# A change to a kernel

A Trainium2 kernel in raw Bass. Each change is traced through the code before it is run; then its result is given, and at the end why.

## The inputs

From the reference program:

~~~python
kernel_name = 'mk_adaln_ffn_d1_seqx_r4_66b874'
~~~

The reference program's inputs, by name, type and shape:

~~~text
x: float32 [4, 512, 512]
cond_2048: float32 [4, 512]
L0_cond_W_emb: float32 [512, 1024]
L0_cond_b_emb: float32 [1024]
L0_cond_g_norm: float32 [512]
L0_cond_W_qkv: float32 [512, 1536]
L0_cond_g_q: float32 [32]
L0_cond_g_k: float32 [32]
L0_cond_W_out: float32 [512, 512]
L0_ffn_ln1_w: float32 [512]
L0_ffn_ln2_w: float32 [512]
L0_ffn_kv_d_w: float32 [512, 128]
L0_ffn_q_d_w: float32 [512, 128]
L0_ffn_k_u_w: float32 [128, 256]
L0_ffn_v_u_w: float32 [128, 512]
L0_ffn_q_u_w: float32 [128, 256]
L0_ffn_rope_k_w: float32 [512, 256]
L0_ffn_rope_q_w: float32 [128, 256]
L0_ffn_o_w: float32 [512, 512]
L0_ffn_sh_gate: float32 [512, 256]
L0_ffn_sh_up: float32 [512, 256]
L0_ffn_sh_down: float32 [256, 512]
L0_ffn_r_gate: float32 [7, 512, 256]
L0_ffn_r_up: float32 [7, 512, 256]
L0_ffn_r_down: float32 [7, 256, 512]
L0_ffn_router_w: float32 [512, 7]
L0_ffn_router_b: float32 [7]
~~~

## The kernel

This version passes the check below. Parts that the changes do not touch are left out, as marked.

~~~python
from contextlib import ExitStack
import math
import numpy as np
import concourse.bass as bass
from concourse import mybir
F32 = mybir.dt.float32
F32R = mybir.dt.float32r
I32 = mybir.dt.int32
ALU = mybir.AluOpType
ACT = mybir.ActivationFunctionType
AX = mybir.AxisListType
P = 128
B, S, D = 4, 512, 512
NT, NC = S // P, D // P
H, DH = 16, 32
RD = DH // 2
LAT = 128
INNER = 256
NE, NR = 8, 7
NI = INNER // P
HPG, NG = P // DH, H * DH // P
SCALE = float(DH) ** -0.5
SCALING = 8.0
EPS_COND, EPS_FFN = 1e-6, 1e-5
NEG = -1e30
MAGIC = 0x5F3759DF
XSTACK = 3 * DH
NSTK = 8
VW = DH + 1
NPR = H // 2
HALF = P // 2
OW = HALF + VW
STEPS_P = 2 * NT
NB = 2 * B
STEPS_H = H * NT
NSTEPS = NB * STEPS_H
LEAD = 14
LAG = 2
GROUP = 4
NX = 2 * GROUP
def phase(k):
    return 1 if k < B else 2
def normalize(j):
    return ([("square", j, t) for t in range(NT)], [("norm", j, n) for n in range(4)], [("scale", j, t) for t in range(NT)])
def before_heads(j):
    keys = [key for part in normalize(j) for key in part] + [("x", j, c) for c in range(NC)]
    for n in range(2 * NT):
        keys += [("qk", j, n)] + ([("hsum", j, n - 1)] if n else [])
    keys += [("hsum", j, 2 * NT - 1)] + [("v", j, t) for t in range(NT)] + [("hnorm", j, n) for n in range(4)]
    for g in range(2):
        keys += [("hscale", j, g, c) for c in "kq"] + [("turn", j, g, c) for c in "kq"]
    return keys
def beside_heads(k):
    i, j, after, at = k - 1, k + 1, k + 2, {}
    def put(steps, keys):
        for m, key in zip(steps, keys):
            at.setdefault(m, []).append(key)
    each = lambda kind, b, n: [(kind, b, x) for x in range(n)]
    turns = lambda b, g: [("turn", b, g, c) for c in "kq"]
    hscales = lambda b, g: [("hscale", b, g, c) for c in "kq"]
    last = j == NB
    if i >= 0:
        put((4,), [("back", i, NPR - 1)])
        put((6,), [("turn_o", i, NC - 1)])
        put((9, 11, 13, 15) if last else (23, 27, 31, 35) if phase(i) == 1 and k < B else (25, 29, 33, 37), each("out", i, NT))
        if phase(i) == 2:
            put((10, 12, 14, 16) if last else (26, 30, 34, 38), each("square2", i, NT))
            put((17, 18, 19, 20) if last else (39, 40, 41, 42), each("norm2", i, 4))
            put((21, 21, 22, 22) if last else (44, 45, 46, 47), each("scale2", i, NT))
            put((23, 25, 27, 29) if last else (49, 51, 53, 55), each("x2", i, NC))
            put((31, 33) if last else (57, 59), each("router", i, 2))
    if k == 0:
        square, norm, scale = normalize(j)
        put((4, 5, 6, 7), square)
        put((8, 8, 9, 9), norm)
        put((10, 10, 11, 11), scale)
        for g, m in ((2, 1), (3, 9)):
            put((m, m + 1), hscales(0, g))
            put((m + 3, m + 5), turns(0, g))
    if j < NB:
        put((12, 13, 15, 16) if k == 0 else (0, 1, 2, 3), each("x", j, NC))
    if j < NB and phase(j) == 1:
        for n, m in enumerate((17, 18, 20, 21, 23, 24, 26, 27) if k == 0 else (3, 5, 7, 11, 13, 15, 19, 21)):
            put((m, m + 2), [("qk", j, n), ("hsum", j, n)])
        put((30, 31, 32, 33) if k == 0 else (24, 25, 26, 27), each("hnorm", j, 4))
        put((26, 30, 33, 39) if k == B - 2 else (39, 47, 55, 61), each("v", j, NT))
        for g in range(NG):
            late = 3 if k == 0 and g == 0 else 0
            put((28, 29) if g == 0 and k else (33, 34) if g == 0 else (30 + 8 * g, 31 + 8 * g), hscales(j, g))
            put((32 + 8 * g + late, 34 + 8 * g + late), turns(j, g))
    elif j < NB:
        put((5, 7), [("kv_d", j), ("q_d", j)])
        for n in range(2 * NT):
            put((9 + 2 * n, 10 + 2 * n), [("qk", j, n), ("rope", j, n)])
        put((27, 31, 35, 39), each("v", j, NT))
        for g in range(NG):
            put((32 + 8 * g, 34 + 8 * g), turns(j, g))
    if after < NB:
        square, norm, scale = normalize(after)
        put((40, 41, 42, 43), square)
        put((44, 45, 46, 47), norm)
        put((51, 52, 53, 54), scale)
    for p in range(NPR - 1):
        put((STEPS_P * p + 12,), [("back", k, p)])
    put((22, 38, 54) if last else (38, 46, 54), each("turn_o", k, NC - 1))
    if k == 0:
        put(range(40, 40 + NC), [("wo1", n) for n in range(NC)])
    if k == B - 2:
        put(range(57, 64), [("w2", n) for n in range(7)])
    if k == B:
        put(range(51, 55), [("wo2", n) for n in range(4)])
    if last:
        put(range(40, 40 + NC + NI), [("ws", n) for n in range(NC + NI)])
    return at
FIRST = before_heads(0)
BESIDE = [beside_heads(k) for k in range(NB)]
LAST = NB - 1
AFTER = [("back", LAST, NPR - 1), ("turn_o", LAST, NC - 1)] + [("out", LAST, t) for t in range(NT)]
AFTER += [("square2", LAST, t) for t in range(NT)] + [("x2", LAST, c) for c in range(NC)] + [("router", LAST, n) for n in range(2)]
def head_step(M):
    k, m = divmod(M, STEPS_H)
    p, n = divmod(m, STEPS_P)
    return k, 2 * p + n % 2, n // 2
def max_turn(M):
    p, m = divmod(M + LEAD - STEPS_P - 1, STEPS_P)
    return p if m == 0 and 0 < p < NB * NPR else None
def loads_at(m):
    if m % STEPS_P:
        return ()
    q = m // STEPS_P + 3
    return (q // NPR, q % NPR),
def pair_done(M):
    m = M - (STEPS_P - 1) - LAG - 1
    return m // STEPS_P if m >= 0 and m % STEPS_P == 0 else None
IN_ORDER = list(FIRST) + [("max", 0)]
for M_ in range(NSTEPS):
    IN_ORDER += [("max", max_turn(M_))] if max_turn(M_) else []
    IN_ORDER += BESIDE[M_ // STEPS_H].get(M_ % STEPS_H, [])
IN_ORDER += AFTER
def numbered(kinds):
    return {key: n for n, key in enumerate(x for x in IN_ORDER if kinds(x))}
RING_NO = numbered(lambda x: x[0] in ("max", "x", "qk", "v", "turn", "kv_d", "q_d", "back", "turn_o", "out", "x2", "router"))
VALUE_NO = numbered(lambda x: x[0] in ("x", "turn") and x[1] < B and x[-1] != "k")
HI_NO = numbered(lambda x: x[0] in ("kv_d", "q_d", "turn_o", "x2") or x[0] in ("x", "turn") and x not in VALUE_NO)
NV = len(VALUE_NO)
NSHARED = B * NT
NROUTED = (2 * B * S - NR) // P + NR
NTILES = NSHARED + NROUTED
EARLY = 12
ROUTED = range(EARLY, EARLY + NROUTED)
SPARE = P
def shared_no(i):
    return i if i < EARLY else i - NROUTED
LAST_EXPERT = NR - 1
EXPERT_ORDER = (0, 1, 3, 2, 4, 5, 6)
SMALL_AT, TILES_AT, TILES_SIZE = 1152, 8160, 24576
WEIGHTS_AT, SBUF_END = TILES_AT + TILES_SIZE, 229344
class Ring:
    def __init__(self, name, sem, banks, no=None):
        self.banks, self.n, self.no = banks, len(banks), no
        self.full = [sem(f"{name}_full{i}") for i in range(self.n)]
        self.free = [sem(f"{name}_free{i}") for i in range(self.n)]
    def item(self, m):
        return self.no[m] if self.no else m
    def bank(self, m):
        return self.banks[self.item(m) % self.n]
    def wait_free(self, eng, m):
        m = self.item(m)
        if m >= self.n:
            eng.wait_ge(self.free[m % self.n], m // self.n)
    def wait_full(self, eng, m):
        m = self.item(m)
        eng.wait_ge(self.full[m % self.n], m // self.n + 1)
    def wait_read(self, eng, m):
        m = self.item(m)
        eng.wait_ge(self.free[m % self.n], m // self.n + 1)
    def filled(self, ins, m):
        ins.then_inc(self.full[self.item(m) % self.n], 1)
    def cleared(self, ins, m):
        ins.then_inc(self.free[self.item(m) % self.n], 1)
def build(nc, x_d, cond_d, wemb_d, bemb_d, gnorm_d, wqkv_d, gq_d, gk_d, wout_d, ln1_d, ln2_d, kvd_d,
          qd_d, ku_d, vu_d, qu_d, rk_d, rq_d, ow_d, gate_d, up_d, down_d, rw_d, rb_d, cos_d, sin_d,
          out_d):
    dram = lambda name, shape: nc.dram_tensor(name, shape, F32, kind="Internal").ap()
# ... lines 185 to 189 left out
    with ExitStack() as ctx:
        sem = lambda name: ctx.enter_context(nc.semaphore(name))
        psum = ctx.enter_context(nc.psum_tensor("psum", [P, 8, 512], F32))
        at = lambda name, where, shape, dt=F32: nc.alloc_sbuf_tensor_at(name, shape, dt, offset=where)
        class Strip:
            def __init__(self, where):
                self.where = where
            def __call__(self, name, shape, dt=F32):
                t = at(name, self.where, shape, dt)
                self.where += -(-math.prod(shape[1:]) * 4 // 32) * 32
                return t
# ... lines 201 to 226 left out
        xth, xtl = tiles("tile_x_hi", [P, 2, NC, P], F32R), tiles("tile_x_lo", [P, 2, NC, P], F32R)
        hth, htl = tiles("tile_h_hi", [P, 2, NI, P], F32R), tiles("tile_h_lo", [P, 2, NI, P], F32R)
        sg, hv = tiles("tile_gate", [P, 2, INNER]), tiles("tile_h", [P, 2, INNER])
        yb = tiles("tile_y", [P, 2, D])
# ... lines 231 to 262 left out
        last_ = Strip(WEIGHTS_AT)
        esh, esl = last_("shared_hi", [P, NC + NI, 512], F32R), last_("shared_lo", [P, NC + NI, 512], F32R)
        es_raw = at("shared_raw", WEIGHTS_AT + 4 * (NC + NI) * 512, [P, NC + NI, 512])
        erh, erl = last_("routed_hi", [P, NR, NC + NI, 512], F32R), last_("routed_lo", [P, NR, NC + NI, 512], F32R)
        ew_size = 4 * (NC + NI) * 512
        er_lo_at = last_.where - NR * ew_size
        ew_raw = [at(f"expert{e}_raw", er_lo_at + e * ew_size, [P, NC + NI, 512]) for e in range(NR)]
        assert rest.where <= last_.where <= SBUF_END
        apart = Strip(er_lo_at - ew_size)
# ... lines 272 to 332 left out
        XB, GB, HB, YB = (4, 5), (2, 3), 6, 7
        X2_SLOT, ROUTER_SLOT, UPTO_SLOT, COUNT_SLOT, TABLE_SLOT = 1, (2, 3), 4, 5, (6, 7)
        STEP_COUNTED, STEP_TABLE = 28, (50, 61)
        SPLIT = [(s, e, h) for e, at_ in zip(EXPERT_ORDER, ((0, 1), (1, 2), (3, 4), (5, 5), (6, 7), (8, 9), (10, 10)))
                 for h, s in enumerate(at_)]
        CONSTANTS, MEMORY = 8, 4
        def before(key, kind):
            return sum(x[0] == kind for x in IN_ORDER[:IN_ORDER.index(key)])
        W2_D, W2_KU, W2_Q, W2_VU = 0, 2048, 2304, 2816
        W2_CUT = [(n * 512, 512) for n in range(6)] + [(3072, 256)]
        def wait_stack(eng, p):
            eng.wait_ge(stack_ld[p % 4], 96 * (p // 4 + 1))
        block = ctx.enter_context(nc.Block())
        @block.sync
        def _(sp):
            def split_no(j, g):
                return NG * j + g + 1
            def store_k(j, g):
                ring.wait_read(sp, ("turn", j, g, "k"))
                if j:
                    for a in range(2):
                        wait_stack(sp, NPR * (j - 1) + 2 * g + a)
                sp.dma_start(split_s[g][:, 2:4], split[:, 2:4, :].bitcast(F32)).then_inc(k_st, 16)
            def store_q(j, g):
                if j < B:
                    sp.wait_ge(v_lo, VALUE_NO["turn", j, g, "q"] + 1)
                else:
                    ring.wait_read(sp, ("turn", j, g, "q"))
                sp.dma_start(split_s[g][:, 0:2], split[:, 0:2, :].bitcast(F32)).then_inc(q_st, 16)
            def load_pair(k, q):
                p = NPR * k + q
                if p >= 4:
                    sk.wait_full(sp, STEPS_P * (p - 4) + STEPS_P - 1)
                src = split_s[q // 2].rearrange("(h p) c t -> p c h t", p=DH)
                heads, at_ = slice(q % 2 * 2, q % 2 * 2 + 2), p % 4 * 2
                for n, (stored, parts) in enumerate(((k_st, (2, 2, 3)), (q_st, (0, 1, 0)))):
                    sp.wait_ge(stored, 16 * split_no(k, q // 2))
                    for role, c in enumerate(parts):
                        sp.dma_start(stack[DH * role:DH * role + DH, 1 - n, at_:at_ + 2, :].bitcast(F32),
                                     src[:, c, heads, :]).then_inc(stack_ld[p % 4], 16)
            def place_rows(p):
                ring.wait_read(sp, ("max", p))
                at_ = p % 4 * 2
                sp.dma_start(stack[XSTACK:XSTACK + 1, 0, at_:at_ + 2, :].bitcast(F32).rearrange("a h (t c) -> a (h t) c", c=P),
                             mrow[DH * (p % 2):DH * (p % 2) + 2 * NT, :].bitcast(F32)).then_inc(rows_ld[p % 2], 16)
            def load_x(j):
                if j:
                    ring.wait_full(sp, ("x", j - 1, NC - 1))
                if j < B:
                    src = x_d[j].rearrange("(t p) n -> p t n", p=P)
                else:
                    src = x1_s[j - B]
                    sp.wait_ge(y1_st, 16 * (j - B + 1))
                sp.dma_start(xt[:, :, :], src).then_inc(x_ld, 16)
            def store_x1(i):
                for t in (NT - 2, NT - 1):
                    ring.wait_read(sp, ("out", i, t))
                sp.dma_start(x1_s[i], yt[:, :, :]).then_inc(y1_st, 16)
            def load_residuals(i):
                if i > B:
                    ring.wait_full(sp, ("x2", i - 1, NC - 1))
                    sp.wait_ge(x2_st, 16 * (i - B))
                    sp.wait_ge(acc_st, 16 * (i - B))
                else:
                    sp.wait_ge(y1_st, 16 * B)
                sp.dma_start(yt[:, :, :], x_d[i - B].rearrange("(t p) n -> p t n", p=P)).then_inc(r_ld, 16)
                sp.dma_start(res[:, :, :], x1_s[i - B]).then_inc(r_ld, 16)
            def store_acc(i):
                sp.wait_ge(acc_ok, NT * (i - B + 1))
                sp.dma_start(by_batch(acc_s)[i - B], yt[:, :, :]).then_inc(acc_st, 16)
            def store_x2(i):
                sp.wait_ge(h_n, NT * (i - B + 1))
                sp.dma_start(by_batch(x2_s)[i - B], res[:, :, :]).then_inc(x2_st, 16)
            sp.dma_start(vrow[0:16, :], cond_d.rearrange("b (c p) -> (b c) p", p=P)).then_inc(v_ld, 16)
            for row, rows, src in ((16, 8, bemb_d), (24, 4, gnorm_d), (28, 4, ln1_d)):
                sp.dma_start(vrow[row:row + rows, :], src.rearrange("(c p) -> c p", p=P)).then_inc(v_ld, 16)
            for row, src in ((32, gq_d), (33, gk_d)):
                sp.dma_start(vrow[row:row + 1, :].rearrange("a (h d) -> a h d", d=DH),
                             src.rearrange("(a d) -> a d", a=1).unsqueeze(1).broadcast_to([1, HPG, DH])).then_inc(v_ld, 16)
            load_x(0)
            for n in range(2):
                sp.dma_start(wemb[:, 2 * n:2 * n + 2, :],
                             wemb_d.rearrange("(k p) n -> p k n", p=P)[:, 2 * n:2 * n + 2]).then_inc(wemb_ld, 16)
            for c in range(NC):
                sp.dma_start(w1_raw[:, c, :], wqkv_d[c * P:(c + 1) * P, :]).then_inc(w1_ld[c // 2], 16)
            sp.dma_start(rope[:, 0], cos_d.rearrange("(t p) r -> p t r", p=P)).then_inc(v2_ld, 16)
            sp.dma_start(rope[:, 1], sin_d.rearrange("(t p) r -> p t r", p=P)).then_inc(v2_ld, 16)
            sp.dma_start(rwt[:, :, 0:NR], rw_d.rearrange("(c p) e -> p c e", p=P)).then_inc(v2_ld, 16)
            sp.dma_start(rb[:, 0:NR], rb_d.rearrange("(a e) -> a e", a=1).broadcast_to([P, NR])).then_inc(v2_ld, 16)
            sp.dma_start(o1_raw[:, :, :], wout_d.rearrange("(c p) n -> p c n", p=P)).then_inc(o1_ld, 16)
            sp.wait_ge(c_ok, CONSTANTS)
            for t_ in (acc_s, x2_s):
                sp.dma_start(t_[B * S:, :], oh[:, 0, :].bitcast(F32)).then_inc(spare_set, 16)
            for g in range(2):
                store_k(0, g)
                store_q(0, g)
                for a in range(2):
                    load_pair(0, 2 * g + a)
            load_x(1)
            place_rows(0)
            for k in range(NB):
                i, j = k - 1, k + 1
                for m in range(STEPS_H):
                    if max_turn(k * STEPS_H + m) is not None:
                        place_rows(max_turn(k * STEPS_H + m))
                    if i >= B and m == (0 if k == LAST else 12):
                        load_residuals(i)
                    for next_, q in loads_at(m):
                        if k + next_ < NB and (k or m):
                            load_pair(k + next_, q)
                    if m == (20 if k == 0 else 4) and k + 2 < NB:
                        load_x(k + 2)
                    if i >= 0 and phase(i) == 1 and m == 44:
                        store_x1(i)
                    if i >= 0 and phase(i) == 2 and m == (20 if k == LAST else 44):
                        store_acc(i)
                    if i >= 0 and phase(i) == 2 and m == (28 if k == LAST else 52):
                        store_x2(i)
                    for key in BESIDE[k].get(m, ()):
                        if key[0] == "turn":
                            {"k": store_k, "q": store_q}[key[3]](*key[1:3])
                    if k == B - 2 and m == 44:
                        ring.wait_full(sp, ("v", B - 1, NT - 1))
                        fc = lambda w: w.rearrange("(c p) n -> p c n", p=P)
                        for to, width, src in ((0, 128, kvd_d), (128, 128, qd_d), (256, 256, rk_d)):
                            sp.dma_start(w2_raw[:, 0:2048].rearrange("p (c n) -> p c n", c=NC)[:, :, to:to + width],
                                         fc(src)).then_inc(w2_ld, 16)
                        for to, width, src in ((W2_KU, 256, ku_d), (W2_Q, 256, qu_d), (W2_Q + 256, 256, rq_d),
                                               (W2_VU, 512, vu_d)):
                            sp.dma_start(w2_raw[:, to:to + width], src).then_inc(w2_ld, 16)
                    if k == B and m == 44:
                        ring.wait_full(sp, ("out", B - 1, NT - 1))
                        sp.dma_start(o2_raw[:, :, :], ow_d.rearrange("(c p) n -> p c n", p=P)).then_inc(o2_ld, 16)
                        sp.dma_start(ln2row[:, :], ln2_d.rearrange("(a n) -> a n", a=1).broadcast_to([P, D])).then_inc(o2_ld, 16)
                    if k == NB - 1 and m == 36:
                        ring.wait_full(sp, ("v", LAST, NT - 1))
                        for to, src in ((0, gate_d), (INNER, up_d)):
                            sp.dma_start(es_raw[:, 0:NC, to:to + INNER],
                                         src[0].rearrange("(c p) i -> p c i", p=P)).then_inc(es_ld, 16)
                        sp.dma_start(es_raw[:, NC:, :], down_d[0].rearrange("(c p) i -> p c i", p=P)).then_inc(es_ld, 16)
            load_residuals(LAST)
            def load_rows(i):
                u = shared_no(i)
                if i >= 2:
                    sp.wait_ge(t_mm, i - 1)
                sp.dma_start(xg[:, i % 2, :], x2_s[u * P:(u + 1) * P, :]).then_inc(xg_ld[i % 2], 16)
            def load_acc(i):
                u = shared_no(i)
                if i in (ROUTED.stop, ROUTED.stop + 1):
                    for q in range(2):
                        sp.wait_ge(y_added[q], 16 * (NROUTED // 2))
                elif i >= 2:
                    sp.wait_ge(y_st[i % 2], 16 * (u // 2))
                sp.dma_start(yb[:, i % 2, :], acc_s[u * P:(u + 1) * P, :]).then_inc(acc_ld[i % 2], 16)
            def store(i):
                u = shared_no(i)
                sp.wait_ge(y_out, i + 1)
                sp.dma_start((acc_s if i < EARLY else out_rows)[u * P:(u + 1) * P, :], yb[:, i % 2, :])\
                    .then_inc(y_st[i % 2], 16)
            for i in range(2):
                sp.wait_ge(x2_st, 16 * (B - 1))
                load_rows(i)
            sp.wait_ge(pv_mm, NSTEPS)
            sp.wait_ge(acc_st, 16 * (B - 1))
            for i in range(2):
                load_acc(i)
            for i in range(2, 4):
                load_rows(i)
            store_acc(LAST)
            for s in range(EARLY):
                if s + 4 < EARLY:
                    load_rows(s + 4)
                if 2 <= s + 1 < EARLY:
                    load_acc(s + 1)
                store(s)
                if s == 0:
                    store_x2(LAST)
            late = range(ROUTED.stop, NTILES)
            for i in late:
# ... lines 512 to 522 left out
        def _(pe):
            def three(out, lhs, rhs):
                n = len(lhs)
                for i, ((ah, al), (bh, bl)) in enumerate(zip(lhs, rhs)):
                    nc.tensor.matmul(out, ah, bh, start=(i == 0), stop=False)
                    nc.tensor.matmul(out, al, bh, start=False, stop=False)
                    last = nc.tensor.matmul(out, ah, bl, start=False, stop=(i == n - 1))
                return last
            def turn(key, src):
                ring.wait_free(pe, key)
                for t in range(NT):
                    last = nc.tensor.transpose(psum[:, ring.bank(key), t * P:(t + 1) * P], src(t), ident[:, :])
                ring.filled(last, key)
            def product(key, lhs, rhs):
                ring.wait_free(pe, key)
                n = rhs[0][0].shape[-1]
                ring.filled(three(psum[:, ring.bank(key), 0:n], lhs, rhs), key)
            def chans():
                return [(xh[:, c, :], xl[:, c, :]) for c in range(NC)]
            def tokens(t):
                return [(xh[:, c, t * P:(t + 1) * P], xl[:, c, t * P:(t + 1) * P]) for c in range(NC)]
            def o_tokens(t):
                return [(oh[:, c, t * P:(t + 1) * P], ol[:, c, t * P:(t + 1) * P]) for c in range(NC)]
            def w1(at_, n):
                return [(w1h[:, c, at_:at_ + n], w1l[:, c, at_:at_ + n]) for c in range(NC)]
            def w2(at_, n):
                return w2h[:, at_:at_ + n], w2l[:, at_:at_ + n]
            def w2d(at_, n):
                return [w2(W2_D + c * 512 + at_, n) for c in range(NC)]
            def latent(n, t):
                return kqh[:, n, t * P:(t + 1) * P], kql[:, n, t * P:(t + 1) * P]
            def beside(key):
                kind, j, *at_ = key
                if kind == "x":
                    c, = at_
                    if c == 0:
                        pe.wait_ge(x_n, NT * (j + 1))
                    turn(key, lambda t: xt[:, t, c * P:(c + 1) * P])
                elif kind == "kv_d":
                    for c in (NC - 2, NC - 1):
                        ring.wait_read(pe, ("x", j, c))
                    if j == B:
                        pe.wait_ge(w2_lo, len(W2_CUT))
                    product(key, w2d(0, P), chans())
                elif kind == "q_d":
                    product(key, w2d(P, P), chans())
                elif kind == "qk":
# ... lines 570 to 576 left out
                    elif c == 0:
                        if t == 0:
                            for x in ("kv_d", "q_d"):
                                ring.wait_read(pe, (x, j))
                        product(key, [latent(1, t)], [w2(W2_Q, 512)])
# ... lines 582 to 585 left out
                elif kind == "v":
# ... lines 587 to 589 left out
                    else:
                        product(key, [latent(0, t)], [w2(W2_VU, 512)])
                elif kind == "turn":
                    g, c = at_
                    if j < B:
                        pe.wait_ge(h_sc, 2 * NG * j + 2 * g + (1 if c == "k" else 2))
                    elif g == 0 and c == "k":
                        pe.wait_ge(rot_add, 2 * NT * (j - B + 1))
                    col = (D if c == "k" else 0) + g * P
                    turn(key, lambda t: qk[:, t, col:col + P])
                elif kind == "back":
                    p, = at_
                    o.wait_read(pe, NPR * j + p)
                    ring.wait_free(pe, key)
                    for t in range(NT):
                        last = nc.tensor.transpose(psum[:, ring.bank(key), t * P:t * P + OW],
                                                   ev[0:OW, p % 2, t * P:(t + 1) * P], ident[0:OW, 0:OW])
                    ring.filled(last, key)
                elif kind == "turn_o":
                    c, = at_
                    for p in (2 * c, 2 * c + 1):
                        ring.wait_read(pe, ("back", j, p))
                    turn(key, lambda t: oc[:, c % 2, t, :])
                elif kind == "out":
                    t, = at_
                    if t == 0:
                        for c in (NC - 2, NC - 1):
                            ring.wait_read(pe, ("turn_o", j, c))
                        if j == 0:
                            pe.wait_ge(o1_lo, NC)
# ... lines 620 to 622 left out
                    product(key, o_tokens(t), [(wo[:, c, :], wl_[:, c, :]) for c in range(NC)])
                elif kind == "x2":
                    c, = at_
                    if c == 0:
                        pe.wait_ge(h_n, NT * (j - B + 1))
                    turn(key, lambda t: res[:, t, c * P:(c + 1) * P])
                elif kind == "router":
                    if at_[0] == 0:
                        for c in (NC - 2, NC - 1):
                            ring.wait_read(pe, ("x2", j, c))
                        if j == B:
                            pe.wait_ge(rw_lo, 1)
                        ring.wait_free(pe, key)
                        last = three(psum[0:NE, ring.bank(key), :], [(rwh[:, c, :], rwl[:, c, :]) for c in range(NC)], chans())
                    else:
                        ring.wait_read(pe, ("router", j, 0))
                        ring.wait_free(pe, key)
                        for t in range(NT):
# ... lines 641 to 643 left out
            def scores(M):
                k, h, t = head_step(M)
                if M % STEPS_P == 0:
                    wait_stack(pe, M // STEPS_P)
                sq.wait_free(pe, M)
                causal = phase(k) == 2
                n = (t + 1) * P if causal else S
                bank = sq.bank(M)
# ... lines 652 to 657 left out
            def turn_max(p):
                key = ("max", p)
                ring.wait_free(pe, key)
                for m in (STEPS_P - 2, STEPS_P - 1):
                    sq.wait_read(pe, STEPS_P * p + m)
                ring.filled(nc.tensor.transpose(psum[0:2 * NT, ring.bank(key), 0:P], nmax[:, p % 2, :], ident[:, :]), key)
            def scores_t(M):
                k, h, t = head_step(M)
                if M % STEPS_P == 0:
                    p = M // STEPS_P
                    pe.wait_ge(rows_ld[p % 2], 16 * (p // 2 + 1))
                sk.wait_free(pe, M)
                causal = phase(k) == 2
                lo = t * P if causal else 0
                bank = sk.bank(M)
# ... lines 673 to 678 left out
            def pv(M):
                k, h, t = head_step(M)
                p, side = M // STEPS_P, h % 2 * HALF
                if M % STEPS_P == 0:
                    o.wait_free(pe, p)
                if M % STEPS_H == 0:
                    for n in (NT - 2, NT - 1):
                        ring.wait_read(pe, ("v", k, n))
                sk.wait_read(pe, M)
                lo = t * P if phase(k) == 2 else 0
                nc.tensor.matmul(psum[side:side + VW, o.bank(p), lo:S], vals[k % 2][:, t, h, :], probs[:, M % NX, lo:S],
                                 start=(t == 0), stop=(t == NT - 1)).then_inc(pv_mm, 1)
# ... lines 691 to 708 left out
            for M in range(NSTEPS + LAG):
                if M + LEAD < NSTEPS:
                    scores(M + LEAD)
                if M < NSTEPS:
                    if max_turn(M) is not None:
                        turn_max(max_turn(M))
                    scores_t(M)
                if (M - LAG) % GROUP == GROUP - 1 and M > LAG:
                    for n in range(GROUP):
                        pv(M - LAG - GROUP + 1 + n)
                if M < NSTEPS:
                    for key in BESIDE[M // STEPS_H].get(M % STEPS_H, ()):
                        if key in RING_NO:
                            beside(key)
# ... lines 723 to 736 left out
            def weight(i, n, c):
                if i not in ROUTED:
                    return (esh, esl)[n][:, c, :]
                return (erh, erl)[n][:, bass.ds(expert[i], 1), c, :].rearrange("p a n -> p (a n)")
            def gate_up(i, half):
                q = i % 2
                if half == 0:
                    if i == 0:
                        pe.wait_ge(es_lo, NC + NI)
                    if i == EARLY:
                        pe.wait_ge(er_lo, 3 * NR)
# ... lines 748 to 763 left out
            def turn_h(i):
                q = i % 2
                pe.wait_ge(h_v, i + 1)
                if i >= 2:
                    pe.wait_ge(h_lo, i - 1)
                elif i == 0:
                    sq.wait_read(pe, NSTEPS - 3)
                for n in range(NI):
                    last = nc.tensor.transpose(psum[:, HB, (q * NI + n) * P:(q * NI + n + 1) * P],
                                               hv[:, q, n * P:(n + 1) * P], ident[:, :])
                last.then_inc(h_mm, 1)
            def down(i):
# ... lines 776 to 779 left out
                else:
                    o.wait_read(pe, NB * NPR - 1)
                for n in range(NI):
                    out = psum[:, YB, :]
                    nc.tensor.matmul(out, hth[:, q, n, :], weight(i, 0, NC + n), start=(n == 0), stop=False)
                    nc.tensor.matmul(out, htl[:, q, n, :], weight(i, 0, NC + n), start=False, stop=False)
                    last = nc.tensor.matmul(out, hth[:, q, n, :], weight(i, 1, NC + n), start=False, stop=(n == NI - 1))
                last.then_inc(y_mm, 1)
            def routing(s):
                if s == X2_SLOT:
                    for c in range(NC):
                        beside(("x2", LAST, c))
                elif s in ROUTER_SLOT:
                    beside(("router", LAST, ROUTER_SLOT.index(s)))
                elif s == UPTO_SLOT:
                    pe.wait_ge(lg_ok, B)
# ... lines 796 to 805 left out
                elif s in TABLE_SLOT:
                    k = TABLE_SLOT.index(s)
                    pe.wait_ge(g_step, STEP_TABLE[k])
                    for j in range(B * NT):
                        last = nc.tensor.matmul(psum[:, 1, P:P + 2 * NROUTED], onehot[:, j, :],
                                                load[:, j].rearrange("p a n -> p (a n)"),
                                                start=(k == 0 and j == 0), stop=(k == 1 and j == B * NT - 1))
                    last.then_inc(g_mm_r, 1)
            tile_turn(0)
# ... lines 815 to 831 left out
        def _(act):
            def copy(out, src):
                return nc.scalar.activation(out, src, ACT.Copy)
            def bank_of(key):
                ring.wait_full(act, key)
                return psum[:, ring.bank(key), :]
            def hi_of(key, out):
                copy(out, bank_of(key)).then_inc(hi_ok, 1)
            def hi_of_value(key, out):
                n = VALUE_NO[key]
                act.wait_ge(v_ok, n + 1)
                copy(out, vs[:, n % 2, :]).then_inc(v_hi, 1)
            def beside(key):
                kind, j, *at_ = key
                if kind == "square":
# ... lines 847 to 850 left out
                    act.wait_ge(x_sq, NT * j + t)
                    act.wait_ge(h_sq, before(key, "square2"))
                    act.wait_ge(lg_ok, before(key, "router") // 2)
                    nc.scalar.activation(junk[:, :], xt[:, t, :], ACT.Square, accum_out=sst[:, t:t + 1]).then_inc(x_sq, 1)
                elif kind == "square2":
                    t, = at_
                    ring.wait_read(act, ("out", j, t))
# ... lines 858 to 864 left out
                elif kind == "x":
# ... lines 866 to 868 left out
                    else:
                        hi_of(key, xh[:, c, :])
                elif kind == "x2":
                    c, = at_
                    hi_of(key, xh[:, c, :])
                elif kind == "kv_d":
                    hi_of(key, kqh[:, 0, :])
                elif kind == "q_d":
# ... lines 877 to 910 left out
            def max_rows(p):
                key = ("max", p)
                ring.cleared(copy(mrow[DH * (p % 2):DH * (p % 2) + 2 * NT, :], bank_of(key)[0:2 * NT, 0:P]), key)
            def pair_out(p):
                act.wait_ge(pv_mm, STEPS_P * (p + 1))
                if p >= 2:
                    ring.wait_full(act, ("back", *divmod(p - 2, NPR)))
                o.cleared(copy(ev[0:OW, p % 2, :], psum[0:OW, o.bank(p), :]), p)
            def weights(key):
# ... lines 920 to 969 left out
            def load_expert(n):
                e = EXPERT_ORDER[n]
                if n >= 2:
                    act.wait_ge(er_ld[n % 2], 48 * (n // 2))
                for at_, src in ((0, gate_d), (INNER, up_d)):
                    act.dma_start(ew_raw[e][:, 0:NC, at_:at_ + INNER],
                                  src[1 + e].rearrange("(c p) i -> p c i", p=P)).then_inc(er_ld[n % 2], 16)
                act.dma_start(ew_raw[e][:, NC:, :],
                              down_d[1 + e].rearrange("(c p) i -> p c i", p=P)).then_inc(er_ld[n % 2], 16)
            def split_expert(n, e, c):
                act.wait_ge(er_ld[n % 2], 48 * (n // 2 + 1))
                nc.scalar.activation(erh[:, e, 2 * c:2 * c + 2, :], ew_raw[e][:, 2 * c:2 * c + 2, :],
                                     ACT.Copy).then_inc(er_hi, 1)
            def hi_of_x(i):
                act.wait_ge(t_mm, i + 1)
                if i >= 2:
                    act.wait_ge(g_mm, i - 1)
                nc.scalar.activation(xth[:, i % 2].rearrange("p c t -> p (c t)"), psum[:, XB[i % 2], :],
                                     ACT.Copy).then_inc(x_hi, 1)
            def silu(i):
                act.wait_ge(g_mm, i + 1)
                if i >= 2:
                    act.wait_ge(h_v, i - 1)
                nc.scalar.activation(sg[:, i % 2, :], psum[:, GB[i % 2], 0:INNER], ACT.Silu).then_inc(g_silu, 1)
            def hi_of_h(i):
                act.wait_ge(h_mm, i + 1)
                if i >= 2:
                    act.wait_ge(y_mm, i - 1)
                q = i % 2
                nc.scalar.activation(hth[:, q].rearrange("p n t -> p (n t)"), psum[:, HB, q * INNER:(q + 1) * INNER],
                                     ACT.Copy).then_inc(h_hi, 1)
# ... lines 1001 to 1058 left out
            def lo_of_value(key, hi, out):
                n = VALUE_NO[key]
                pool.wait_ge(v_hi, n + 1)
                nc.gpsimd.tensor_tensor(out, vs[:, n % 2, :], hi.bitcast(F32), ALU.subtract).then_inc(v_lo, 1)
# ... lines 1063 to 1133 left out
            def split_expert(n, e):
                for c in range(3):
                    pool.wait_ge(er_hi, 3 * n + c + 1)
                    nc.gpsimd.tensor_tensor(erl[:, e, 2 * c:2 * c + 2, :], ew_raw[e][:, 2 * c:2 * c + 2, :],
                                            erh[:, e, 2 * c:2 * c + 2, :].bitcast(F32), ALU.subtract).then_inc(er_lo, 1)
            def gather(i):
                r = ROUTED.index(i)
                pool.wait_ge(t_mm, i - 1)
                nc.gpsimd.indirect_dma_start(xg[:, i % 2, :], None, x2_s[:, :],
                                             bass.IndirectOffsetOnAxis(ap=row_of[:, r:r + 1], axis=0))\
                    .then_inc(xg_got[i % 2], 16)
            def scatter(i):
                r = ROUTED.index(i)
                pool.wait_ge(y_out, i + 1)
                if r == 0:
                    for q in range(2):
                        pool.wait_ge(y_st[q], 16 * (EARLY // 2))
                else:
                    pool.wait_ge(y_added[(r - 1) % 2], 16 * ((r - 1) // 2 + 1))
                nc.gpsimd.indirect_dma_start(acc_s[:, :], bass.IndirectOffsetOnAxis(ap=row_of[:, r:r + 1], axis=0),
                                             yb[:, i % 2, :], None, compute_op=ALU.add).then_inc(y_added[r % 2], 16)
# ... lines 1155 to 1170 left out
        def _(dve):
            class Chain:
                def __init__(self, s):
                    self.s, self.n = s, 0
                def __call__(self, ins):
                    self.n += 1
                    ins.then_inc(self.s, 1)
                    dve.wait_ge(self.s, self.n)
            V = nc.vector
            link = Chain(step)
            def rsqrt_part(k, x, y, t, mean, eps):
                if k == 0:
                    link(V.tensor_scalar(x, x, mean, eps, ALU.mult, ALU.add))
                    link(V.tensor_scalar(y.bitcast(I32), x.bitcast(I32), 1, None, ALU.logical_shift_right))
                    link(V.tensor_scalar(y.bitcast(I32), y.bitcast(I32), -1, MAGIC, ALU.mult, ALU.add))
                else:
                    link(V.scalar_tensor_tensor(out=t, in0=y, scalar=-0.5, in1=y, op0=ALU.mult, op1=ALU.mult))
                    link(V.tensor_tensor(t, t, x, ALU.mult))
                    link(V.scalar_tensor_tensor(out=y, in0=t, scalar=1.5, in1=y, op0=ALU.add, op1=ALU.mult))
            def lo_of(key, hi, out):
                dve.wait_ge(hi_ok, HI_NO[key] + 1)
                ring.cleared(V.tensor_tensor(out, psum[:, ring.bank(key), :], hi.bitcast(F32), ALU.subtract), key)
            def value(key, s1, s2):
                n = VALUE_NO[key]
                ring.wait_full(dve, key)
                if n >= 2:
                    dve.wait_ge(v_lo, n - 1)
                src = psum[:, ring.bank(key), :]
                if s2 is None:
                    V.tensor_scalar(vs[:, n % 2, :], src, s1, None, ALU.mult).then_inc(v_ok, 1)
                else:
                    V.tensor_scalar(vs[:, n % 2, :], src, s1, s2, ALU.mult, ALU.add).then_inc(v_ok, 1)
                dve.wait_ge(v_ok, n + 1)
                dve.sem_inc(ring.free[RING_NO[key] % 2], 1)
# ... lines 1205 to 1314 left out
            def maximum(M):
                k, h, t = head_step(M)
                sq.wait_full(dve, M)
                n = (t + 1) * P if phase(k) == 2 else S
                c = h % 2 * NT + t
                sq.cleared(V.tensor_reduce(nmax[:, M // STEPS_P % 2, c:c + 1], psum[:, sq.bank(M), 0:n], AX.X, ALU.max,
                                           negate=True), M)
# ... lines 1322 to 1365 left out
            def lo_of_x(i):
                dve.wait_ge(x_hi, i + 1)
                V.tensor_tensor(xtl[:, i % 2].rearrange("p c t -> p (c t)"), psum[:, XB[i % 2], :],
                                xth[:, i % 2].rearrange("p c t -> p (c t)").bitcast(F32), ALU.subtract).then_inc(x_lo, 1)
            def hidden(i):
                q = i % 2
                dve.wait_ge(g_silu, i + 1)
                if i >= 2:
                    dve.wait_ge(h_mm, i - 1)
                V.tensor_tensor(hv[:, q, :], psum[:, GB[q], INNER:], sg[:, q, :], ALU.mult).then_inc(h_v, 1)
            def lo_of_h(i):
                q = i % 2
                dve.wait_ge(h_hi, i + 1)
                V.tensor_tensor(htl[:, q].rearrange("p n t -> p (n t)"), psum[:, HB, q * INNER:(q + 1) * INNER],
                                hth[:, q].rearrange("p n t -> p (n t)").bitcast(F32), ALU.subtract).then_inc(h_lo, 1)
# ... lines 1381 to 1395 left out
            def over_tokens(a, n):
                return a.unsqueeze(1).broadcast_to([P, B * NT, n])
            def over_last(a, n):
                return a.unsqueeze(2).broadcast_to([P, B * NT, n])
# ... lines 1400 to 1431 left out
            def weigh():
                glink(V.tensor_tensor(wsum[:, 0, :], best[:, 0, :], best[:, 1, :], ALU.add))
                glink(V.reciprocal(wsum[:, 1, :], wsum[:, 0, :]))
                glink(V.scalar_tensor_tensor(out=wtop[:, :, :], in0=best[:, :, :], scalar=1.0 / SCALING,
                                            in1=wsum[:, 1, :].unsqueeze(1).broadcast_to([P, 2, B * NT]),
                                            op0=ALU.mult, op1=ALU.mult))
# ... lines 1438 to 1456 left out
            def fill_tables(k):
                if k:
                    dve.wait_ge(g_mm_r, 3)
                glink(V.tensor_tensor(hit[:, :, :], over_tokens(upto[:, 0:NROUTED], NROUTED),
                                     over_last(part[:, 0, k, :], NROUTED), ALU.is_equal))
                glink(V.tensor_tensor(load[:, :, 0, :], hit[:, :, :], over_last(tok1[:, :], NROUTED), ALU.mult))
                glink(V.tensor_tensor(load[:, :, 1, :], hit[:, :, :], over_last(wtop[:, k, :], NROUTED), ALU.mult))
                glink(V.tensor_tensor(onehot[:, :, :], over_tokens(upto[:, :], P), over_last(part[:, 1, k, :], P),
                                     ALU.is_equal))
                return glink.n
            def experts_of_tiles():
                n_ = upto[:, 0:NROUTED]
                glink(V.tensor_scalar(ef[:, :], n_, ends[1][:, 8:9], None, ALU.is_ge))
                for e in range(1, NR - 1):
                    glink(V.scalar_tensor_tensor(out=ef[:, :], in0=n_, scalar=ends[1][:, 8 + e:9 + e], in1=ef[:, :],
                                                op0=ALU.is_ge, op1=ALU.add))
                glink(V.tensor_copy(expert_of[:, :], ef[:, :]))
            def read_tables():
                dve.wait_ge(g_mm_r, 4)
                tok = psum[:, 1, P:P + NROUTED]
                glink(V.tensor_scalar(rtmp[:, :], tok, 0.0, spare1[:, 0:1], ALU.is_equal, ALU.mult))
                glink(V.tensor_tensor(rf[:, :], tok, rtmp[:, :], ALU.add))
                glink(V.tensor_scalar(row_of[:, :], rf[:, :], -1.0, None, ALU.add))
                glink(V.tensor_copy(w_of[:, :], psum[:, 1, P + NROUTED:P + 2 * NROUTED]))
                dve.sem_inc(routed, 1)
# ... lines 1482 to 1515 left out
_INS = ['x', 'cond_2048', 'L0_cond_W_emb', 'L0_cond_b_emb', 'L0_cond_g_norm', 'L0_cond_W_qkv', 'L0_cond_g_q',
# ... lines 1517 to 1519 left out
def rope_tables():
    half = RD // 2
    freq = (1.0 / np.float32(10000.0) ** (np.arange(0, RD, 2, dtype=np.float32) / np.float32(RD))).astype(np.float32)
    ang = np.outer(np.arange(S, dtype=np.float32), freq).astype(np.float32)
    cos, sin = np.cos(ang), np.sin(ang)
    return (np.concatenate([cos, cos], 1).astype(np.float32), np.concatenate([-sin, sin], 1).astype(np.float32))
def kernel(**inputs):
# ... lines 1527 to 1536 left out
    for name in _INS:
        a = np.ascontiguousarray(data[name])
        arrays[f"in_{name}_dram"] = a
        args.append(nc.dram_tensor(f"in_{name}_dram", a.shape, mybir.dt.from_np(a.dtype), kind="ExternalInput").ap())
    args.append(nc.dram_tensor("out_dram", (B, S, D), F32, kind="ExternalOutput").ap())
# ... lines 1542 to 1545 left out
~~~

## The check

Each version is built for the chip and then run in the instruction-level simulator with its race detector on. The run must end, and the outputs must be finite and agree with the reference within bounds. A version can fail by a data race, a semaphore race, a deadlock, NaN or inf, wrong values, a read of memory that it has not written, or a refusal by the build. The simulator fills memory that was never written with NaN and refuses most reads of bytes that still belong to an earlier tile.

## Change 1, to the kernel above

~~~diff
--- before.py
+++ after.py
@@ -58,38 +58,36 @@
     each = lambda kind, b, n: [(kind, b, x) for x in range(n)]
     turns = lambda b, g: [("turn", b, g, c) for c in "kq"]
     hscales = lambda b, g: [("hscale", b, g, c) for c in "kq"]
-    last = j == NB
     if i >= 0:
-        put((4,), [("back", i, NPR - 1)])
-        put((6,), [("turn_o", i, NC - 1)])
-        put((9, 11, 13, 15) if last else (23, 27, 31, 35) if phase(i) == 1 and k < B else (25, 29, 33, 37), each("out", i, NT))
+        put((5,), [("back", i, NPR - 1)])
+        put((8,), [("turn_o", i, NC - 1)])
+        put((23, 27, 31, 35) if phase(j) == 1 else (25, 29, 33, 37), each("out", i, NT))
         if phase(i) == 2:
-            put((10, 12, 14, 16) if last else (26, 30, 34, 38), each("square2", i, NT))
-            put((17, 18, 19, 20) if last else (39, 40, 41, 42), each("norm2", i, 4))
-            put((21, 21, 22, 22) if last else (44, 45, 46, 47), each("scale2", i, NT))
-            put((23, 25, 27, 29) if last else (49, 51, 53, 55), each("x2", i, NC))
-            put((31, 33) if last else (57, 59), each("router", i, 2))
+            put((26, 30, 34, 38), each("square2", i, NT))
+            put((39, 40, 41, 42), each("norm2", i, 4))
+            put((43, 44, 45, 46), each("scale2", i, NT))
+            put((47, 49, 51, 53), each("x2", i, NC))
+            put((55, 59), each("router", i, 2))
     if k == 0:
         square, norm, scale = normalize(j)
         put((4, 5, 6, 7), square)
         put((8, 8, 9, 9), norm)
         put((10, 10, 11, 11), scale)
+        put((12, 13, 15, 16), each("x", j, NC))
         for g, m in ((2, 1), (3, 9)):
             put((m, m + 1), hscales(0, g))
             put((m + 3, m + 5), turns(0, g))
-    if j < NB:
-        put((12, 13, 15, 16) if k == 0 else (0, 1, 2, 3), each("x", j, NC))
     if j < NB and phase(j) == 1:
         for n, m in enumerate((17, 18, 20, 21, 23, 24, 26, 27) if k == 0 else (3, 5, 7, 11, 13, 15, 19, 21)):
             put((m, m + 2), [("qk", j, n), ("hsum", j, n)])
         put((30, 31, 32, 33) if k == 0 else (24, 25, 26, 27), each("hnorm", j, 4))
-        put((26, 30, 33, 39) if k == B - 2 else (39, 47, 55, 61), each("v", j, NT))
+        put((26, 30, 33, 39) if k == B - 2 else (39, 47, 55, 59), each("v", j, NT))
         for g in range(NG):
             late = 3 if k == 0 and g == 0 else 0
             put((28, 29) if g == 0 and k else (33, 34) if g == 0 else (30 + 8 * g, 31 + 8 * g), hscales(j, g))
             put((32 + 8 * g + late, 34 + 8 * g + late), turns(j, g))
     elif j < NB:
-        put((5, 7), [("kv_d", j), ("q_d", j)])
+        put((2, 5), [("kv_d", j), ("q_d", j)])
         for n in range(2 * NT):
             put((9 + 2 * n, 10 + 2 * n), [("qk", j, n), ("rope", j, n)])
         put((27, 31, 35, 39), each("v", j, NT))
@@ -100,17 +98,17 @@
         put((40, 41, 42, 43), square)
         put((44, 45, 46, 47), norm)
         put((51, 52, 53, 54), scale)
-    for p in range(NPR - 1):
-        put((STEPS_P * p + 12,), [("back", k, p)])
-    put((22, 38, 54) if last else (38, 46, 54), each("turn_o", k, NC - 1))
+        put((60, 61, 62, 63), each("x", after, NC))
+    put(range(13, 64, STEPS_P), each("back", k, NPR - 1))
+    put((38, 46, 57), each("turn_o", k, NC - 1))
     if k == 0:
         put(range(40, 40 + NC), [("wo1", n) for n in range(NC)])
     if k == B - 2:
         put(range(57, 64), [("w2", n) for n in range(7)])
     if k == B:
-        put(range(51, 55), [("wo2", n) for n in range(4)])
-    if last:
-        put(range(40, 40 + NC + NI), [("ws", n) for n in range(NC + NI)])
+        put(range(59, 63), [("wo2", n) for n in range(4)])
+    if k == NB - 1:
+        put(range(50, 50 + NC + NI), [("ws", n) for n in range(NC + NI)])
     return at
 FIRST = before_heads(0)
 BESIDE = [beside_heads(k) for k in range(NB)]
@@ -435,23 +433,23 @@
                 for m in range(STEPS_H):
                     if max_turn(k * STEPS_H + m) is not None:
                         place_rows(max_turn(k * STEPS_H + m))
-                    if i >= B and m == (0 if k == LAST else 12):
-                        load_residuals(i)
                     for next_, q in loads_at(m):
                         if k + next_ < NB and (k or m):
                             load_pair(k + next_, q)
-                    if m == (20 if k == 0 else 4) and k + 2 < NB:
-                        load_x(k + 2)
-                    if i >= 0 and phase(i) == 1 and m == 44:
-                        store_x1(i)
-                    if i >= 0 and phase(i) == 2 and m == (20 if k == LAST else 44):
-                        store_acc(i)
-                    if i >= 0 and phase(i) == 2 and m == (28 if k == LAST else 52):
-                        store_x2(i)
-                    for key in BESIDE[k].get(m, ()):
+                    if i >= B and m == 14:
+                        load_residuals(i)
+                    for key in BESIDE[k].get(m - 2, ()):
                         if key[0] == "turn":
                             {"k": store_k, "q": store_q}[key[3]](*key[1:3])
-                    if k == B - 2 and m == 44:
+                    if m == (22 if k == 0 else 6) and k + 2 < NB:
+                        load_x(k + 2)
+                    if i >= 0 and phase(i) == 1 and m == 46:
+                        store_x1(i)
+                    if i >= 0 and phase(i) == 2 and m == 46:
+                        store_acc(i)
+                    if i >= 0 and phase(i) == 2 and m == 54:
+                        store_x2(i)
+                    if k == B - 2 and m == 46:
                         ring.wait_full(sp, ("v", B - 1, NT - 1))
                         fc = lambda w: w.rearrange("(c p) n -> p c n", p=P)
                         for to, width, src in ((0, 128, kvd_d), (128, 128, qd_d), (256, 256, rk_d)):
@@ -460,11 +458,11 @@
                         for to, width, src in ((W2_KU, 256, ku_d), (W2_Q, 256, qu_d), (W2_Q + 256, 256, rq_d),
                                                (W2_VU, 512, vu_d)):
                             sp.dma_start(w2_raw[:, to:to + width], src).then_inc(w2_ld, 16)
-                    if k == B and m == 44:
+                    if k == B and m == 54:
                         ring.wait_full(sp, ("out", B - 1, NT - 1))
                         sp.dma_start(o2_raw[:, :, :], ow_d.rearrange("(c p) n -> p c n", p=P)).then_inc(o2_ld, 16)
                         sp.dma_start(ln2row[:, :], ln2_d.rearrange("(a n) -> a n", a=1).broadcast_to([P, D])).then_inc(o2_ld, 16)
-                    if k == NB - 1 and m == 36:
+                    if k == NB - 1 and m == 38:
                         ring.wait_full(sp, ("v", LAST, NT - 1))
                         for to, src in ((0, gate_d), (INNER, up_d)):
                             sp.dma_start(es_raw[:, 0:NC, to:to + INNER],
~~~

### Trace

Step 1. The diff, hunk by hunk.
- `beside_heads`, first hunk: `back` of pair 7 moves from m=4 to 5 and `turn_o` 3 from 6 to 8. The `last` variants disappear, and `out`, `square2`, `norm2`, `scale2`, `x2` and `router` get new steps. These touch `ev`, `oc`, `oh`, `res`, `xh` and ring banks.
- Same hunk: `x` of j=1 stays at 12, 13, 15, 16 for k=0, and the put at 0..3 goes. The last `v` moves from 61 to 59, and `kv_d`/`q_d` move from (5, 7) to (2, 5).
- Second hunk: `x` of `after` is put at 60..63. `back` moves from 8p+12 to 8p+13, `turn_o` goes to (38, 46, 57), `wo2` to 59..62 and `ws` to 50..55.
- Sync queue hunk: `load_residuals` now comes after `load_pair`, at m=14. The turn stores are taken from `BESIDE[k].get(m - 2, ())`. `load_x`, `store_x1`, `store_acc`, `store_x2` and the w2 load come two steps later.
- Last hunk: the o2 load moves from m=44 to 54, and the shared expert load from 36 to 38.

Step 2. Are the key lists still complete? NPR = 8 and STEPS_P = 8, so `range(13, 64, STEPS_P)` is 13, 21, 29, 37, 45, 53, 61. That is seven steps for `each("back", k, 7)`, p = 0..6. `turn_o` takes three steps for c = 0, 1, 2. The x keys are j=0 in `FIRST`, j=1 in k=0, and j=2..7 from `after` in k=0..5. Each appears once, so RING_NO has every key.

Step 3. Does `back` still find its data and its slot? PE issues the pv group of pair p when (M-2)%4 == 3, the last at M = 8p+9. `pair_done` names p at M = 8p+10, and `back` is at 8p+13, or m=5 of the next k for p=7. `pair_out(p+2)` falls at 8p+26 and waits `ring.wait_full(act, ("back", ...))` for pair p. The producer comes first in each case.

Step 4. `oc[:, c % 2]` across the new steps: `turn_o` 0 at 38 needs back 0 and 1 (13, 21). `turn_o` 1 at 46 needs back 2 and 3 (29, 37). `turn_o` 2 at 57 needs 45 and 53, and `turn_o` 3 at 8 of the next k needs 61 and 5. Back 4 at 45 refills half 0 after the read at 38, and back 6 at 61 refills half 1 after 46. The program order of these keys is consistent.

Step 5. Could `x` at 60..63 overwrite `xh` while PE still reads it? Phase 1 `v` ends at 59, and router 0, which reads `chans()`, is at 55. The ACT write for a later block goes through `bank_of`, which waits for the full transpose. The Trainium skill states that matmuls complete in program order, so the transpose at 60 being full covers the reads at 59. The write is ordered. The lines around the x write (866 to 868) are left out and nothing rests on them.

Step 6. Is `xt` reloaded too early? `load_x(k + 2)` at m=6 (22 for k=0) waits `ring.wait_full(sp, ("x", j - 1, NC - 1))`. For k=0 that key is at m=16. For k=1 it is ("x", 2, 3) at m=63 of k=0. Both lie before the load, and the squares at 40..43 come after it.

Step 7. The sync queue by hand in k=0. Before the loop, stores run for g=0 and 1 and pairs 0 to 3 are loaded. Each `store_q` adds 16, so `q_st` can reach 32 and `k_st` 32. For g=2, `for g, m in ((2, 1), (3, 9))` puts the turns at m+3 = 4 ("k") and m+5 = 6 ("q"). With `get(m - 2, ())` the sync queue issues `store_k(0, 2)` at m=6 and `store_q(0, 2)` at m=8.

Step 8. What else happens at m=8? `loads_at(8)` gives q = 1 + 3 = 4, so (0, 4). The guard `k + next_ < NB and (k or m)` is true, so `load_pair(0, 4)` is called. Its group is 4 // 2 = 2 and `split_no(0, 2)` is 4*0+2+1 = 3. It waits `k_st` >= 48, which `store_k(0, 2)` at m=6 supplies, then `q_st` >= 48.

Step 9. Which comes first inside m=8? The new body has `for next_, q in loads_at(m)` first, and the `BESIDE[k].get(m - 2, ())` loop after it. So `sp.wait_ge(q_st, 48)` stands on the sync queue ahead of the DMA that would raise `q_st` from 32 to 48. The only printed increment of `q_st` is in `store_q`, on this same queue. In the code before the change that store was issued at m=6, two steps before the load, which is why the same wait was met. A sequencer does not pass its own wait, so this one is never met.

Step 10. Does the stall spread? PE calls `scores(M + 14)`, and pair 4 begins at step 32, so at M=18 `wait_stack(pe, 4)` wants `stack_ld[0]` at 192. Pair 0 gave 96, and pair 4 issues only its three k-part DMAs, 48 more. PE stops there, and ACT, DVE and Pool run out of input.

Step 11. Other pairs, briefly. Group 3 of k=0 has turns at 12 and 14, stores at 14 and 16, and its first load at m=24, which is fine. For k+1, group 0 is stored by 39 at the latest and loaded at 40, and group 1 has its stores at 42 and 44 with its load at 56. Only pair 4 of k=0 is inverted.

Step 12. Is anything met before it? The steps m=0..8 of k=0 keep the same turns, squares and norms on the compute engines, and no `back` is due before 13. No unordered access shows there in the printed lines. The sync engine waiting for its own later store is certain on every schedule, so the forecast is a deadlock, found by a simulator that stops.

Verdict before the run: it deadlocks (chance of passing: 3 in 100).

### Result

The version deadlocked.

~~~text
DeadlockException: Deadlock detected!
simulate(): machine quiescent with 8 timeline(s) still parked — deadlock:
  Core 0: SP waits for an instruction of its own.
  Core 0: SP is stuck at I-236 (DMACopy, kernel.py:369): split_q_stored (Sem145) is 32 and must be >= 48. SP I-240 (DMACopy, kernel.py:359) would add 16, but comes 3 instructions after this wait, on the same engine; 29 more instructions would add to it.
  Core 0: ACT is stuck at I-12287 (EventSemaphore, just before kernel.py:832): split_q_stored (Sem145) is 32 and must be >= 48. SP I-240 (DMACopy, kernel.py:359) would add 16, but comes 3 instructions after I-236, where SP is stuck; 29 more instructions would add to it.
  Core 0: PL is stuck at I-15544 (TensorTensor, kernel.py:1060): value_hi (Sem135) is 9 and must be >= 10. ACT I-12288 (Activation, kernel.py:832) would add 1, but comes 1 instruction after I-12287, where ACT is stuck; 22 more instructions would add to it.
  Core 0: PE is stuck at I-1669 (EventSemaphore, just before kernel.py:672): max_rows_loaded0 (Sem150) is 16 and must be >= 32. SP I-242 (DMACopy, kernel.py:374) would add 16, but comes 4 instructions after I-236, where SP is stuck; 30 more instructions would add to it.
  Core 0: DVE is stuck at I-16458 (EventSemaphore, just before kernel.py:1200): ring_full1 (Sem160) is 15 and must be >= 16. PE I-1675 (Matmult, kernel.py:532) would add 1, but comes 5 instructions after I-1669, where PE is stuck; 192 more instructions would add to it.
~~~

## Trying a fix

Step 9 found this. SP I-236 is a k-part DMA of `load_pair(0, 4)` waiting for `split_q_stored` 48 at 32; I-240 is `store_q(0, 2)`, queued behind it. The stores must precede loads of the same m, which keeps the two-step delay.

~~~diff
--- before.py
+++ after.py
@@ -434,7 +434,4 @@
                     if max_turn(k * STEPS_H + m) is not None:
                         place_rows(max_turn(k * STEPS_H + m))
-                    for next_, q in loads_at(m):
-                        if k + next_ < NB and (k or m):
-                            load_pair(k + next_, q)
                     if i >= B and m == 14:
                         load_residuals(i)
@@ -442,4 +439,7 @@
                         if key[0] == "turn":
                             {"k": store_k, "q": store_q}[key[3]](*key[1:3])
+                    for next_, q in loads_at(m):
+                        if k + next_ < NB and (k or m):
+                            load_pair(k + next_, q)
                     if m == (22 if k == 0 else 6) and k + 2 < NB:
                         load_x(k + 2)
~~~

At m=8 of k=0 `store_q(0, 2)` now raises `q_st` to 48 before `load_pair(0, 4)`. Only m=8 and m=16 of k=0 hold both a store and a load, and the store at 16 waits for a turn issued at 14, so no new cycle appears. No count changes. The remaining risk is a race hidden behind the deadlock, in left-out waits that relied on the old steps of `x`, `kv_d` or `turn_o`; the printed order supports them. Chance of passing: 80 in 100.

The patched version passed the check.

The pass confirms that the stores, placed before the loads, end the deadlock (not run on a chip). The patch cures the fault and keeps the delay of two steps. At m=16 it also queues pair 5's load behind `store_q(0, 3)`, though group 2 is already stored. Two wordings are wrong. "a k-part DMA" is a q-part one, since the k parts precede the `q_st` wait. "must precede" holds at m=8 alone.

## Why change 1 failed

A queue cannot pass its own wait, so an increment that only a later instruction of that queue gives can never meet it. The rule comes from the code and the message. The Trainium skill's DMA page says that a DMA's semaphore wait happens on the issuing sequencer before dispatch, so a chip would hang too (not run). Before the change `store_q(0, 2)` was issued at m=6, ahead of the load.

The trace in hindsight. The forecast of a deadlock was right. Step 9 decided it, with the arithmetic of step 8.

Step 10 is false on the spread: PE does not stop "at M=18" for the stack. It stops earlier, at M=16, where `scores_t` needs `rows_ld[0]` at 16*(2//2+1) = 32 and has 16, because `place_rows(2)` at m=11 is behind the stuck wait. "ACT, DVE and Pool run out of input" is false for ACT, which itself waits for `q_st` >= 48; its wait stands on a left-out line.

Step 1 is false in "come two steps later" for k == LAST: `store_acc` goes from 20 to 46 and `store_x2` from 28 to 54.

Step 5 is false in "goes through `bank_of`" for x of j < B, which are the keys at 60..63 that follow the `v` at 59. They are in `VALUE_NO` and not in `HI_NO`, so ACT copies `vs` in `hi_of_value` after `v_ok`. The wait for the full transpose is DVE's, in `value`, so the order still holds. Its "nothing rests on them" is false as well: the branch for these keys stands in the left-out lines 866 to 868, and that ACT takes `hi_of_value` there is inferred from `VALUE_NO` and `value`.

The pass of the patched version shows that the remaining new steps together meet the check's rules; none of them was run alone.

To carry over. When stores and loads on one queue are shifted by different amounts, recompute for each load the step at which the store it waits for is issued. Where both fall in the same step, read which loop comes first in the body.
